# Normalised multi-head attention with a tanh feed-forward branch and residual output

A Trainium2 kernel in raw Bass, and a series of changes to it. Each change is traced through the code, then its result is given.

The kernel first turns and splits the weights into high and low parts, then normalises and projects 16 blocks of 512 tokens into q, k, v and a feed-forward result held in DRAM. The attention part runs 64 heads through four slots of `q_st`, `k_st` and `v_sb`: `heads` loops over 60 of them and unrolls the last four. For each head the PE forms scores, the scalar engine writes 16 tiles of exponentials into eight `probs` buffers, and the PE multiplies them with v. The row sums are built in two halves, `pool_sum` by GpSimd adds and `dma_sum` by a plain copy followed by accumulating DMAs (`join`), and `add_up` brings them together on the PE. In this part, semaphores with counts worked out mostly from the head and tile number order the engines and DMAs.

## The inputs

The reference program's inputs, by name, type and shape:

~~~text
L0_attn_query: float32 [4, 2048, 512]
L0_attn_mask: int32 [2, 1024]
L0_attn_q_w: float32 [512, 512]
L0_attn_q_b: float32 [512]
L0_attn_k_w: float32 [512, 512]
L0_attn_k_b: float32 [512]
L0_attn_v_w: float32 [512, 512]
L0_attn_v_b: float32 [512]
L0_attn_out_w: float32 [512, 512]
L0_attn_out_b: float32 [512]
L0_ffn_weight: float32 [512, 512]
L0_ffn_aux_weight1: float32 [512, 512]
L0_ffn_aux_weight2: float32 [512, 512]
L0_ffn_bias: float32 [512]
~~~

## The kernel

This version passes the check below.

~~~python
from contextlib import ExitStack
import concourse.bass as bass
from concourse import mybir
F32 = mybir.dt.float32
F32R = mybir.dt.float32r
ACT = mybir.ActivationFunctionType
ALU = mybir.AluOpType
AX = mybir.AxisListType
P = 128
BATCH, SEQ, DIM = 4, 2048, 512
HEADS = 16
DH = DIM // HEADS
CT = DIM // P
BLK = 512
JT = BLK // P
BLOCKS = BATCH * SEQ // BLK
TB = SEQ // BLK
EPS = 1e-5
SCALE = float(DH) ** -0.5
DMA = 16
PRIME = 16
KT = SEQ // P
QT = SEQ // P
QB = SEQ // BLK
ALL_HEADS = BATCH * HEADS
GROUP = 4
ROWS = 3 * DH
MROW = ROWS
PROBS = 8
SM_BANKS, ST_BANKS = 4, 3
UNITS = KT * QB
PER_TILE = UNITS // KT
AHEAD = 4
TURN_UNIT = 8
SUM_UNIT = 40
RECIP_UNIT = 56
CUT = 6
DMA_TILES = [1, 4, 7, 10, 13]
POOL_TILES = [kt for kt in range(KT) if kt not in DMA_TILES]
POOL_ADDS = len(POOL_TILES) - 1
JOINED = (len(DMA_TILES) - 1) * DMA
JOIN_AFTER = {2: 1, 4: 2, 6: 3, 8: 4}
SCALE_ADD = 7
RESULT_TILES = [8, 9]
PACK = SEQ // P
SM_TURN = [*range(TURN_UNIT), "max", *range(TURN_UNIT, SUM_UNIT), "sum", *range(SUM_UNIT, UNITS), None, None]
def sm_place(what):
    return SM_TURN.index(what) % SM_BANKS
def sm_before(what):
    slot = SM_TURN.index(what) - SM_BANKS
    while SM_TURN[slot] is None:
        slot -= SM_BANKS
    return SM_TURN[slot], int(slot < 0)
def st_slot(u):
    return u + (u >= 22) + (u >= 44)
def st_place(u):
    return st_slot(u) % ST_BANKS
def st_units_before(u):
    return next(v for v in range(u - 1, u - UNITS, -1) if st_place(v % UNITS) == st_place(u)) + 1
assert UNITS == 64 and len(SM_TURN) % SM_BANKS == 0 and st_slot(UNITS - 1) == 65
def adds_after(kt):
    return max(1, POOL_TILES.index(kt))
def build_weights(nc, ctx, w, dram, keep):
    with ExitStack() as own:
        sb = lambda name, shape, dt=F32: own.enter_context(nc.sbuf_tensor(name, shape, dt))
        sem = lambda name: own.enter_context(nc.semaphore(name))
        raw = {n: sb(f"raw_{n}", [P, CT, DIM]) for n in ("a1", "w", "a2", "q", "k", "v", "o")}
        a1_t, w_t, m1 = sb("a1_t", [P, CT, DIM]), sb("w_t", [P, CT, DIM]), sb("m1", [P, CT, DIM])
        o_hi, o_lo = sb("o_hi", [P, CT, DIM], F32R), sb("o_lo", [P, CT, DIM], F32R)
        bank = own.enter_context(nc.psum_tensor("w_bank", [P, 8, BLK], F32))
        loaded = {n: sem(f"loaded_{n}") for n in raw}
        ident_ready, bank_ready, high_ready, bank_free = sem("ident_ready"), sem("bank_ready"), sem("high_ready"), sem("bank_free")
        small_loaded, wo_stored = sem("small_loaded"), sem("wo_stored")
        split = {"q": 0, "k": 1, "v": 2}
        banks = [("turn", n, c) for n in ("a1", "w") for c in range(CT)]
        banks += [("m1", "m1", c) for c in range(CT)]
        banks += [("turn", n, c) for n in ("q", "k", "v", "o") for c in range(CT)]
        banks += [("ffn", "ffn", c) for c in range(CT)]
        plain = {"a1": a1_t, "w": w_t, "m1": m1}
        high = lambda n: o_hi if n == "o" else keep["w_hi"][:, split.get(n, 3)]
        low = lambda n: o_lo if n == "o" else keep["w_lo"][:, split.get(n, 3)]
        first_m1 = 2 * CT
        splits = [i for i, (_, n, _) in enumerate(banks) if n not in plain]
        block = own.enter_context(nc.Block())
        @block.sync
        def _(sp):
            for n in ("a1", "w", "a2", "q", "k", "v", "o"):
                sp.dma_start(raw[n][:], w[n].rearrange("(r p) c -> p r c", p=P)).then_inc(loaded[n], DMA)
            sp.wait_ge(bank_free, 2 * CT + CT + 4 * CT)
            sp.dma_start(dram["wo_hi"].rearrange("(r p) c -> p r c", p=P), o_hi[:].bitcast(F32)).then_inc(wo_stored, DMA)
            sp.dma_start(dram["wo_lo"].rearrange("(r p) c -> p r c", p=P), o_lo[:].bitcast(F32)).then_inc(wo_stored, DMA)
            sp.wait_ge(wo_stored, 2 * DMA)
        @block.gpsimd
        def _(pool):
            nc.gpsimd.memset(keep["ident"][:], 0.0).then_inc(ident_ready, 1)
            nc.gpsimd.memset(keep["ones"][:], 1.0)
            nc.gpsimd.memset(keep["power"][:], -0.5)
            pool.wait_ge(ident_ready, 1)
            nc.gpsimd.affine_select(out=keep["ident"][:], in_=keep["ident"][:], compare_op=ALU.not_equal, fill=1.0,
                                    base=0, pattern=[[-1, P]], channel_multiplier=1).then_inc(ident_ready, 1)
        @block.scalar
        def _(act):
            act.dma_start(keep["qk_bias"][:, 0], w["q_b"].rearrange("(g p) -> p g", p=P),
                          allow_slow_non_contiguous=True).then_inc(small_loaded, DMA)
            act.dma_start(keep["qk_bias"][:, 1], w["k_b"].rearrange("(g p) -> p g", p=P),
                          allow_slow_non_contiguous=True).then_inc(small_loaded, DMA)
            for i, n in enumerate(("v_b", "ffn_b", "o_b")):
                act.dma_start(keep["row_bias"][:, i], w[n].partition_broadcast(P)).then_inc(small_loaded, DMA)
            for i in splits:
                act.wait_ge(bank_ready, i + 1)
                _, n, c = banks[i]
                nc.scalar.activation(high(n)[:, c], bank[:, i % 8], ACT.Copy).then_inc(high_ready, 1)
            act.wait_ge(small_loaded, 5 * DMA)
        @block.vector
        def _(dve):
            for i, (_, n, c) in enumerate(banks):
                if n in plain:
                    dve.wait_ge(bank_ready, i + 1)
                    nc.vector.tensor_copy(plain[n][:, c], bank[:, i % 8]).then_inc(bank_free, 1)
                else:
                    dve.wait_ge(high_ready, splits.index(i) + 1)
                    nc.vector.tensor_tensor(low(n)[:, c], bank[:, i % 8], high(n)[:, c].bitcast(F32),
                                            ALU.subtract).then_inc(bank_free, 1)
        @block.tensor
        def _(pe):
            pe.wait_ge(ident_ready, 2)
            for i, (kind, n, c) in enumerate(banks):
                if i >= 8:
                    pe.wait_ge(bank_free, i - 7)
                if kind == "turn":
                    if c == 0:
                        pe.wait_ge(loaded[n], DMA)
                    for r in range(CT):
                        last = nc.tensor.transpose(bank[:, i % 8, r * P:(r + 1) * P], raw[n][:, r, c * P:(c + 1) * P],
                                                   keep["ident"][:])
                else:
                    left, right = (a1_t, raw["a2"]) if kind == "m1" else (w_t, m1)
                    if c == 0:
                        pe.wait_ge(bank_free, first_m1 if kind == "m1" else first_m1 + CT)
                        if kind == "m1":
                            pe.wait_ge(loaded["a2"], DMA)
                    for r in range(CT):
                        last = nc.tensor.matmul(bank[:, i % 8], left[:, r, c * P:(c + 1) * P], right[:, r],
                                                start=(r == 0), stop=(r == CT - 1))
                last.then_inc(bank_ready, 1)
def three_passes(nc, out, left_hi, left_lo, right_hi, right_lo):
    for c in range(CT):
        for n, (a, b) in enumerate(((left_hi, right_hi), (left_hi, right_lo), (left_lo, right_hi))):
            last = nc.tensor.matmul(out, a(c), b(c), start=(c == 0 and n == 0), stop=(c == CT - 1 and n == 2))
    return last
def load_head(eng, dram, h, q_stack, k_stack, v_head, loaded):
    rows = lambda t: dram[t][bass.ds(h * DH, DH), :]
    for stack, parts in ((q_stack, ("q_hi", "q_lo", "q_hi")), (k_stack, ("k_hi", "k_hi", "k_lo"))):
        for i, t in enumerate(parts):
            eng.dma_start(stack[i * DH:(i + 1) * DH, :].bitcast(F32), rows(t)).then_inc(loaded, DMA)
    v_rows = dram["v"][bass.ds((h // HEADS) * SEQ, SEQ), bass.ds((h % HEADS) * DH, DH)]
    eng.dma_start(v_head[:], v_rows.rearrange("(t p) d -> p t d", p=P)).then_inc(loaded, DMA)
def build_project(nc, x, dram, keep, first):
    with ExitStack() as own:
        sb = lambda name, shape, dt=F32: own.enter_context(nc.sbuf_tensor(name, shape, dt))
        sem = lambda name: own.enter_context(nc.semaphore(name))
        x_in = sb("x_in", [P, 2, JT, DIM])
        stats, mean_var, rstd = sb("stats", [P, JT, 6]), sb("mean_var", [P, JT, 2]), sb("rstd", [P, JT])
        xn = sb("xn", [P, JT, DIM])
        xt_hi, xt_lo = sb("xt_hi", [P, 2, CT, BLK], F32R), sb("xt_lo", [P, 2, CT, BLK], F32R)
        qk_hi, qk_lo = sb("qk_hi", [P, 2, CT, BLK], F32R), sb("qk_lo", [P, 2, CT, BLK], F32R)
        v_out, y_out = sb("v_out", [P, JT, DIM]), sb("y_out", [P, JT, DIM])
        turned = own.enter_context(nc.psum_tensor("turned", [P, CT, BLK], F32))
        RING = 4
        proj = own.enter_context(nc.psum_tensor("proj", [P, RING, BLK], F32))
        x_loaded = [sem("x_loaded0"), sem("x_loaded1")]
        stats_ready, mean_ready, var_ready, rstd_ready = sem("stats_ready"), sem("mean_ready"), sem("var_ready"), sem("rstd_ready")
        xn_ready, turned_ready, xt_hi_ready, xt_lo_ready = sem("xn_ready"), sem("turned_ready"), sem("xt_hi_ready"), sem("xt_lo_ready")
        proj_ready, hi_ready, proj_free = sem("proj_ready"), sem("hi_ready"), sem("proj_free")
        tanh_ready, half_y, y_ready = sem("tanh_ready"), sem("half_y"), sem("y_ready")
        qk_stored = [sem("q_stored"), sem("k_stored")]
        v_stored, y_stored = sem("v_stored"), sem("y_stored")
        UNITS = 2 * CT + 2 * JT
        def pairs(eng, body, ahead):
            with eng.Fori(0, BLOCKS // 2 - 1) as i:
                for par in range(2):
                    body(i * 2 + par, par, True)
            for par in range(2):
                body(BLOCKS - 2 + par, par, par == 0 or not ahead)
        block = own.enter_context(nc.Block())
        @block.sync
        def _(sp):
            tokens = lambda t, n: t[bass.ds(n * BLK, BLK), :].rearrange("(j p) c -> p j c", p=P)
            channels = lambda t, n: t[bass.ds((n // TB) * DIM, DIM), bass.ds((n % TB) * BLK, BLK)].rearrange(
                "(g p) t -> p g t", p=P)
            sp.sem_inc(x_loaded[0], PRIME)
            sp.sem_inc(x_loaded[1], PRIME)
            for s in (*qk_stored, v_stored, y_stored):
                sp.sem_inc(s, PRIME)
            for n in range(2):
                sp.dma_start(x_in[:, n], tokens(x, n)).then_inc(x_loaded[n], DMA)
            def body(n, par, ahead):
                for t, names in enumerate((("q_hi", "q_lo"), ("k_hi", "k_lo"))):
                    sp.wait_ge(proj_free, PRIME + n * UNITS + CT * (t + 1))
                    sp.dma_start(channels(dram[names[0]], n), qk_hi[:, t].bitcast(F32)).then_inc(qk_stored[t], DMA)
                    sp.dma_start(channels(dram[names[1]], n), qk_lo[:, t].bitcast(F32)).then_inc(qk_stored[t], DMA)
                sp.wait_ge(proj_free, PRIME + n * UNITS + 2 * CT + JT)
                sp.dma_start(tokens(dram["v"], n), v_out[:]).then_inc(v_stored, DMA)
                sp.wait_ge(y_ready, n * JT + JT)
                sp.dma_start(tokens(dram["y"], n), y_out[:]).then_inc(y_stored, DMA)
                if ahead:
                    sp.dma_start(x_in[:, par], tokens(x, n + 2)).then_inc(x_loaded[par], DMA)
            with sp.Fori(0, BLOCKS // 2 - 1) as i:
                for par in range(2):
                    body(i * 2 + par, par, True)
            for s in qk_stored:
                sp.wait_ge(s, PRIME + 2 * DMA * TB)
            sp.wait_ge(v_stored, PRIME + DMA * TB)
            load_head(sp, dram, 0, first["q_stack"], first["k_stack"], first["v_head"], first["loaded"])
            for par in range(2):
                body(BLOCKS - 2 + par, par, False)
            for s in qk_stored:
                sp.wait_ge(s, PRIME + 2 * DMA * BLOCKS)
            sp.wait_ge(v_stored, PRIME + DMA * BLOCKS)
            sp.wait_ge(y_stored, PRIME + DMA * BLOCKS)
        @block.gpsimd
        def _(pool):
            def deviation(n, par):
                pool.wait_ge(var_ready, n + 1)
                nc.gpsimd.tensor_tensor(rstd[:], rstd[:], keep["power"][:], ALU.pow).then_inc(rstd_ready, 1)
            def body(n, par, ahead):
                if ahead:
                    deviation(n + 1, 1 - par)
                for j in range(JT):
                    pool.wait_ge(tanh_ready, n * JT + j + 1)
                    nc.gpsimd.tensor_tensor(y_out[:, j], y_out[:, j], x_in[:, par, j], ALU.add).then_inc(half_y, 1)
                    pool.wait_ge(half_y, n * JT + j + 1)
                    nc.gpsimd.tensor_tensor(y_out[:, j], y_out[:, j], keep["row_bias"][:, 2], ALU.add).then_inc(y_ready, 1)
            deviation(0, 0)
            pairs(pool, body, True)
        @block.scalar
        def _(act):
            act.sem_inc(hi_ready, PRIME)
            def turn_high(n, par):
                for c in range(CT):
                    act.wait_ge(turned_ready, n * CT + c + 1)
                    nc.scalar.activation(xt_hi[:, par, c], turned[:, c], ACT.Copy).then_inc(xt_hi_ready, 1)
            def body(n, par, ahead):
                for t in range(2):
                    act.wait_ge(qk_stored[t], PRIME + n * (2 * DMA))
                    for g in range(CT):
                        u = t * CT + g
                        act.wait_ge(proj_ready, n * UNITS + u + 1)
                        nc.scalar.activation(qk_hi[:, t, g], proj[:, u % RING], ACT.Identity,
                                             bias=keep["qk_bias"][:, t, g:g + 1]).then_inc(hi_ready, 1)
                if ahead:
                    turn_high(n + 1, 1 - par)
                for j in range(JT):
                    act.wait_ge(proj_free, PRIME + n * UNITS + 2 * CT + JT + j + 1)
                    nc.scalar.activation(y_out[:, j], y_out[:, j], ACT.Tanh).then_inc(tanh_ready, 1)
            turn_high(0, 0)
            pairs(act, body, True)
        @block.vector
        def _(dve):
            dve.sem_inc(proj_free, PRIME)
            dve.sem_inc(xn_ready, PRIME)
            def moments(n, par):
                dve.wait_ge(x_loaded[par], PRIME + DMA * (n // 2 + 1))
                for j in range(JT):
                    last = nc.vector.bn_stats(stats[:, j], x_in[:, par, j])
                last.then_inc(stats_ready, 1)
            def aggregate(n):
                for j in range(JT):
                    last = nc.vector.bn_aggr(mean_var[:, j], stats[:, j])
                last.then_inc(mean_ready, 1)
                dve.wait_ge(mean_ready, n + 1)
                nc.vector.tensor_scalar(rstd[:], mean_var[:, :, 1], EPS, None, ALU.add).then_inc(var_ready, 1)
            def normalize(n, par):
                dve.wait_ge(rstd_ready, n + 1)
                for j in range(JT):
                    last = nc.vector.tensor_scalar(xn[:, j], x_in[:, par, j], mean_var[:, j, 0:1], rstd[:, j:j + 1],
                                                   ALU.subtract, ALU.mult)
                last.then_inc(xn_ready, 1)
            def turn_low(n, par):
                for c in range(CT):
                    dve.wait_ge(xt_hi_ready, n * CT + c + 1)
                    nc.vector.tensor_tensor(xt_lo[:, par, c], turned[:, c], xt_hi[:, par, c].bitcast(F32),
                                            ALU.subtract).then_inc(xt_lo_ready, 1)
            def body(n, par, ahead):
                for u in range(2 * CT):
                    t, g = divmod(u, CT)
                    if u == CT and ahead:
                        moments(n + 1, 1 - par)
                        dve.wait_ge(stats_ready, n + 2)
                    dve.wait_ge(hi_ready, PRIME + n * (2 * CT) + u + 1)
                    nc.vector.scalar_tensor_tensor(qk_lo[:, t, g], proj[:, u % RING], keep["qk_bias"][:, t, g:g + 1],
                                                   qk_hi[:, t, g].bitcast(F32), ALU.add,
                                                   ALU.subtract).then_inc(proj_free, 1)
                    if u == CT and ahead:
                        aggregate(n + 1)
                    if u == CT + 1 and ahead:
                        normalize(n + 1, 1 - par)
                if ahead:
                    turn_low(n + 1, 1 - par)
                for j in range(JT):
                    if j == 0:
                        dve.wait_ge(v_stored, PRIME + n * DMA)
                    u = 2 * CT + j
                    dve.wait_ge(proj_ready, n * UNITS + u + 1)
                    nc.vector.tensor_tensor(v_out[:, j], proj[:, u % RING], keep["row_bias"][:, 0],
                                            ALU.add).then_inc(proj_free, 1)
                for j in range(JT):
                    if j == 0:
                        dve.wait_ge(y_stored, PRIME + n * DMA)
                    u = 2 * CT + JT + j
                    dve.wait_ge(proj_ready, n * UNITS + u + 1)
                    nc.vector.tensor_tensor(y_out[:, j], proj[:, u % RING], keep["row_bias"][:, 1],
                                            ALU.add).then_inc(proj_free, 1)
            moments(0, 0)
            dve.wait_ge(stats_ready, 1)
            aggregate(0)
            normalize(0, 0)
            turn_low(0, 0)
            pairs(dve, body, True)
        @block.tensor
        def _(pe):
            w_hi, w_lo = keep["w_hi"], keep["w_lo"]
            def turn(n, par):
                pe.wait_ge(xn_ready, PRIME + n + 1)
                for c in range(CT):
                    for j in range(JT):
                        last = nc.tensor.transpose(turned[:, c, j * P:(j + 1) * P], xn[:, j, c * P:(c + 1) * P],
                                                   keep["ident"][:])
                    last.then_inc(turned_ready, 1)
            def body(n, par, ahead):
                pe.wait_ge(xt_lo_ready, n * CT + CT)
                x_hi = lambda c: xt_hi[:, par, c]
                x_lo = lambda c: xt_lo[:, par, c]
                for u in range(2 * CT):
                    t, g = divmod(u, CT)
                    pe.wait_ge(proj_free, PRIME + n * UNITS + u - RING + 1)
                    three_passes(nc, proj[:, u % RING], lambda c: w_hi[:, t, c, g * P:(g + 1) * P],
                                 lambda c: w_lo[:, t, c, g * P:(g + 1) * P], x_hi, x_lo).then_inc(proj_ready, 1)
                if ahead:
                    turn(n + 1, 1 - par)
                for u in range(2 * CT, UNITS):
                    t, j = divmod(u - 2 * CT, JT)
                    pe.wait_ge(proj_free, PRIME + n * UNITS + u - RING + 1)
                    three_passes(nc, proj[:, u % RING], lambda c: x_hi(c)[:, j * P:(j + 1) * P],
                                 lambda c: x_lo(c)[:, j * P:(j + 1) * P], lambda c: w_hi[:, 2 + t, c],
                                 lambda c: w_lo[:, 2 + t, c]).then_inc(proj_ready, 1)
            turn(0, 0)
            pairs(pe, body, True)
def build_attend(nc, dram, out, first):
    with ExitStack() as own:
        sb = lambda name, shape, dt=F32: own.enter_context(nc.sbuf_tensor(name, shape, dt))
        ps = lambda name, shape: own.enter_context(nc.psum_tensor(name, shape, F32))
        sem = lambda name: own.enter_context(nc.semaphore(name))
        q_st = [first["q_stack"]] + [sb(f"q_stack{r}", [P, SEQ], F32R) for r in range(1, GROUP)]
        k_st = [first["k_stack"]] + [sb(f"k_stack{r}", [P, SEQ], F32R) for r in range(1, GROUP)]
        v_sb = [first["v_head"]] + [sb(f"v_head{r}", [P, KT, DH]) for r in range(1, GROUP)]
        probs = [sb(f"probs{s}", [P, SEQ]) for s in range(PROBS)]
        pool_sum = [sb(f"pool_sum{s}", [P, SEQ]) for s in range(2)]
        dma_sum = [sb(f"dma_sum{s}", [P, SEQ]) for s in range(2)]
        ones, ident = sb("ones_att", [P, DH]), sb("ident_att", [P, P])
        part_max, row_max = sb("part_max", [P, UNITS]), sb("row_max", [P, QT])
        max_row = sb("max_row", [QT, P], F32R)
        pv_copy = [sb(f"pv_copy{s}", [P, BLK]) for s in range(2)]
        sum_copy = [sb(f"sum_copy{s}", [P, BLK]) for s in range(2)]
        sums_col, ratio_col, ratio = sb("sums_col", [P, PACK]), sb("ratio_col", [P, PACK]), sb("ratio", [P, BLK])
        ctx_out = [sb(f"ctx_out{s}", [P, BLK]) for s in range(2)]
        st_bank = ps("st_bank", [P, ST_BANKS, BLK])
        sm_bank = ps("sm_bank", [P, SM_BANKS, BLK])
        pv_bank = ps("pv_bank", [P, BLK])
        sum_bank, turn_bank = sm_bank[:, sm_place("sum")], sm_bank[0:QT, sm_place("max"), 0:P]
        consts_ready, ident_zero = sem("consts_ready"), sem("ident_zero")
        head_loaded = [first["loaded"]] + [sem(f"head_loaded{r}") for r in range(1, GROUP)]
        row_loaded = [sem(f"row_loaded{r}") for r in range(GROUP)]
        scores_ready, probs_ready, tile_used = sem("scores_ready"), sem("probs_ready"), sem("tile_used")
        max_scores_ready, max_scores_read = sem("max_scores_ready"), sem("max_scores_read")
        row_max_ready, turned_ready, max_row_ready = sem("row_max_ready"), sem("max_turned"), sem("max_row_ready")
        first_copied, join_due, joined = sem("first_copied"), sem("join_due"), sem("joined")
        pool_added, sums_ready, recip_ready, context_ready = sem("pool_added"), sem("sums_ready"), sem("recip_ready"), sem("context_ready")
        pv_copied, sums_copied = sem("pv_copied"), sem("sums_copied")
        sums_stored, sums_loaded, ratio_stored, ratio_loaded = sem("sums_stored"), sem("sums_loaded"), sem("ratio_stored"), sem("ratio_loaded")
        context_stored = [sem("context_stored0"), sem("context_stored1")]
        wo_hi, wo_lo = sb("wo_hi_sb", [P, CT, DIM], F32R), sb("wo_lo_sb", [P, CT, DIM], F32R)
        tiled = lambda t: t[:].rearrange("p (c t) -> p c t", c=CT)
        ctx_in = [tiled(q_st[0]).bitcast(F32), tiled(k_st[0]).bitcast(F32)]
        y_in = [tiled(pool_sum[0]), tiled(q_st[3]).bitcast(F32)]
        ctx_hi, ctx_lo = [tiled(q_st[2]), tiled(q_st[1])], [tiled(k_st[2]), tiled(k_st[1])]
        res = [tiled(probs[kt % PROBS]) for kt in RESULT_TILES]
        out_banks = [sm_bank[:, b] for b in range(SM_BANKS) if b != sm_place("sum")] + [st_bank[:, 0]]
        assert len(out_banks) == JT and BLK == DIM
        w_loaded = sem("wo_loaded")
        ctx_loaded, y_loaded = [sem("ctx_loaded0"), sem("ctx_loaded1")], [sem("y_loaded0"), sem("y_loaded1")]
        hi_ready, lo_ready, bank_ready, res_ready = sem("ctx_hi_ready"), sem("ctx_lo_ready"), sem("out_bank_ready"), sem("res_ready")
        stored = [sem("stored0"), sem("stored1")]
        HEAD_DMAS = 7
        CTX_DMAS = QB
        def heads(eng, body):
            with eng.Fori(0, ALL_HEADS // GROUP - 1) as i:
                after = eng.snap(i + 1)
                for r in range(GROUP):
                    body(i * GROUP + r, r, GROUP, after * GROUP + (r + 1 - GROUP))
            for r in range(GROUP):
                body(ALL_HEADS - GROUP + r, r, GROUP - 1 - r, ALL_HEADS - GROUP + r + 1)
        def block_pairs(eng, body):
            with eng.Fori(1, BLOCKS // 2 - 1) as i:
                for par in range(2):
                    body(i * 2 + par, par, True)
            for par in range(2):
                body(BLOCKS - 2 + par, par, False)
        block = own.enter_context(nc.Block())
        @block.sync
        def _(sp):
            for s in (*head_loaded, *row_loaded, *context_stored, *stored):
                sp.sem_inc(s, PRIME)
            sp.sem_inc(first_copied, PRIME)
            def load(h, r):
                load_head(sp, dram, h, q_st[r], k_st[r], v_sb[r], head_loaded[r])
            def load_row(h, r):
                sp.wait_ge(max_row_ready, h + 1)
                sp.dma_start(q_st[r][MROW:MROW + 1, :].bitcast(F32), max_row[:].bitcast(F32)).then_inc(row_loaded[r], DMA)
            def first_tile(h, r):
                sp.wait_ge(probs_ready, PRIME + h * UNITS + QB * (DMA_TILES[0] + 1))
                sp.dma_start(dma_sum[r % 2][:], probs[DMA_TILES[0] % PROBS][:]).then_inc(first_copied, DMA)
            def spread_ratios(h, r):
                sp.wait_ge(sums_copied, PRIME + h + 1)
                sp.dma_start(dram["sums"][r % 2:r % 2 + 1, :].rearrange("o (q t) -> (o q) t", q=QB),
                             sum_copy[r % 2][0:P:DH, :]).then_inc(sums_stored, DMA)
                sp.wait_ge(sums_stored, h * DMA + DMA)
                sp.dma_start(sums_col[:], dram["sums"][r % 2:r % 2 + 1, :].rearrange("o (p c) -> (o p) c", p=P)
                             ).then_inc(sums_loaded, DMA)
                sp.wait_ge(recip_ready, h + 1)
                sp.dma_start(dram["ratio"][r % 2:r % 2 + 1, :].rearrange("o (p c) -> (o p) c", p=P),
                             ratio_col[:]).then_inc(ratio_stored, DMA)
                sp.wait_ge(ratio_stored, h * DMA + DMA)
                for q in range(QB):
                    row = dram["ratio"][r % 2:r % 2 + 1, q * BLK:(q + 1) * BLK]
                    sp.dma_start(ratio[q * DH:(q + 1) * DH, :], row.broadcast_to([DH, BLK])).then_inc(ratio_loaded, DMA)
            def store(h, r):
                sp.wait_ge(context_ready, PRIME + h + 1)
                for q in range(QB):
                    sp.dma_start(dram["ctx"][bass.ds(h * DH, DH), q * BLK:(q + 1) * BLK],
                                 ctx_out[r % 2][q * DH:(q + 1) * DH, :]).then_inc(context_stored[r % 2], DMA)
            def load_context(n, par):
                src = dram["ctx"][bass.ds((n // TB) * DIM, DIM), bass.ds((n % TB) * BLK, BLK)]
                sp.dma_start(ctx_in[par], src.rearrange("(c p) t -> p c t", p=P)).then_inc(ctx_loaded[par], DMA)
            tokens = lambda t, n: t[bass.ds(n * BLK, BLK), :].rearrange("(j p) c -> p j c", p=P)
            def load_y(n, par):
                sp.dma_start(y_in[par], tokens(dram["y"], n)).then_inc(y_loaded[par], DMA)
            def store_result(n, par):
                sp.wait_ge(res_ready, PRIME + n * JT + JT)
                sp.dma_start(tokens(out, n), res[par]).then_inc(stored[par], DMA)
            for h in range(1, GROUP):
                load(h, h)
            load_row(0, 0)
            first_tile(0, 0)
            load_row(1, 1)
            def body(h, r, more, following):
                if more >= 1:
                    first_tile(following, (r + 1) % GROUP)
                if more == 0:
                    for n in range(2):
                        sp.wait_ge(lo_ready, n + 1)
                        load_context(n + 2, n)
                    load_y(1, 1)
                    store_result(0, 0)
                    load_y(2, 0)
                spread_ratios(h, r)
                if more >= 2:
                    load_row(following + 1, (r + 2) % GROUP)
                store(h, r)
                if not isinstance(h, int):
                    load(h + GROUP, r)
                elif more == 2:
                    sp.dma_start(wo_hi[:].bitcast(F32), dram["wo_hi"].rearrange("(r p) c -> p r c", p=P)).then_inc(w_loaded, DMA)
                    sp.dma_start(wo_lo[:].bitcast(F32), dram["wo_lo"].rearrange("(r p) c -> p r c", p=P)).then_inc(w_loaded, DMA)
                    for n in range(2):
                        load_context(n, n)
                elif more == 1:
                    load_y(0, 0)
            heads(sp, body)
            store_result(1, 1)
            load_y(3, 1)
            for s in context_stored:
                sp.wait_ge(s, PRIME + CTX_DMAS * DMA * ALL_HEADS // 2)
            def output(n, par, ahead):
                if ahead:
                    sp.wait_ge(lo_ready, n + 1)
                    load_context(n + 2, par)
                store_result(n, par)
                if ahead:
                    load_y(n + 2, par)
            block_pairs(sp, output)
            for s in stored:
                sp.wait_ge(s, PRIME + DMA * BLOCKS // 2)
        @block.gpsimd
        def _(pool):
            pool.sem_inc(pool_added, PRIME)
            pool.sem_inc(context_ready, PRIME)
            nc.gpsimd.memset(ident[:], 0.0).then_inc(ident_zero, 1)
            nc.gpsimd.memset(ones[:], 1.0).then_inc(consts_ready, 1)
            pool.wait_ge(ident_zero, 1)
            nc.gpsimd.affine_select(out=ident[:], in_=ident[:], compare_op=ALU.not_equal, fill=1.0, base=0,
                                    pattern=[[-1, P]], channel_multiplier=1).then_inc(consts_ready, 1)
            for r in range(GROUP):
                pool.wait_ge(consts_ready, 2 + r)
                nc.gpsimd.memset(k_st[r][MROW:MROW + 1, :].bitcast(F32), 1.0).then_inc(consts_ready, 1)
            def add(h, r, i):
                total, kt = pool_sum[r % 2], POOL_TILES[i + 1]
                if i == 0:
                    pool.wait_ge(sums_ready, PRIME + h - 1)
                pool.wait_ge(probs_ready, PRIME + h * UNITS + QB * (kt + 1))
                one = probs[POOL_TILES[0] % PROBS] if i == 0 else total
                if i:
                    pool.wait_ge(pool_added, PRIME + h * POOL_ADDS + i)
                nc.gpsimd.tensor_tensor(total[:], one[:], probs[kt % PROBS][:], ALU.add).then_inc(pool_added, 1)
            def join(h, r, j):
                if j == 1:
                    pool.wait_ge(first_copied, PRIME + h * DMA + DMA)
                else:
                    pool.wait_ge(joined, h * JOINED + (j - 1) * DMA)
                pool.sem_inc(join_due, 1)
                nc.gpsimd.dma_start(dma_sum[r % 2][:], probs[DMA_TILES[j] % PROBS][:],
                                    accum_op=ALU.add).then_inc(joined, DMA)
            def scale(h, r):
                pool.wait_ge(pv_copied, PRIME + h + 1)
                pool.wait_ge(ratio_loaded, h * (QB * DMA) + QB * DMA)
                pool.wait_ge(context_stored[r % 2], PRIME + (h // 2) * (CTX_DMAS * DMA))
                nc.gpsimd.tensor_tensor(ctx_out[r % 2][:], pv_copy[r % 2][:], ratio[:], ALU.mult).then_inc(context_ready, 1)
            def sum_up(h, r, i):
                add(h, r, i)
                if i in JOIN_AFTER:
                    join(h, r, JOIN_AFTER[i])
            for i in range(POOL_ADDS):
                sum_up(0, 0, i)
            def body(h, r, more, following):
                for i in range(POOL_ADDS):
                    if i == SCALE_ADD:
                        scale(h, r)
                    if more >= 1:
                        sum_up(following, (r + 1) % GROUP, i)
            heads(pool, body)
        @block.scalar
        def _(act):
            for s in (probs_ready, pv_copied, sums_copied):
                act.sem_inc(s, PRIME)
            def exps(h, kt):
                for q in range(QB):
                    if q == 0:
                        act.wait_ge(tile_used, PRIME + h * KT + kt - PROBS + 1)
                        old, back = ((kt - PROBS), 0) if kt >= PROBS else (kt - PROBS + KT, 1)
                        if old in POOL_TILES:
                            act.wait_ge(pool_added, PRIME + h * POOL_ADDS - back * POOL_ADDS + adds_after(old))
                        elif old == DMA_TILES[0]:
                            act.wait_ge(first_copied, PRIME + h * DMA + DMA)
                        elif not (back and isinstance(h, int) and h == 0):
                            act.wait_ge(joined, h * JOINED - back * JOINED + DMA_TILES.index(old) * DMA)
                    act.wait_ge(scores_ready, h * UNITS + kt * QB + q + 1)
                    nc.scalar.activation(probs[kt % PROBS][:, q * BLK:(q + 1) * BLK],
                                         st_bank[:, st_place(kt * QB + q)], ACT.Exp,
                                         scale=SCALE).then_inc(probs_ready, 1)
            def copy_bank(h, r, bank, copies, ready, value, copied):
                act.wait_ge(ready, value)
                act.wait_ge(context_ready, PRIME + h - 1)
                nc.scalar.activation(copies[r % 2][:], bank[:], ACT.Copy).then_inc(copied, 1)
            def copy_pv(h, r):
                copy_bank(h, r, pv_bank, pv_copy, tile_used, PRIME + h * KT + KT, pv_copied)
            def copy_sums(h, r):
                copy_bank(h, r, sum_bank, sum_copy, sums_ready, PRIME + h + 1, sums_copied)
            def high(n, par):
                act.wait_ge(ctx_loaded[par], (n // 2) * DMA + DMA)
                act.wait_ge(res_ready, PRIME + n * JT - JT)
                nc.scalar.activation(ctx_hi[par], ctx_in[par], ACT.Copy).then_inc(hi_ready, 1)
            for kt in range(CUT):
                exps(0, kt)
            def body(h, r, more, following):
                for kt in range(CUT, KT):
                    exps(h, kt)
                if more:
                    for kt in range(CUT):
                        exps(following, kt)
                        if kt == 1:
                            copy_pv(h, r)
                        if kt == CUT - 1:
                            copy_sums(h, r)
                else:
                    act.wait_ge(context_ready, PRIME + h)
                    high(0, 0)
                    copy_pv(h, r)
                    high(1, 1)
                    copy_sums(h, r)
            heads(act, body)
            for n in range(2, 4):
                high(n, n % 2)
            block_pairs(act, lambda n, par, ahead: high(n + 2, par) if ahead else None)
        @block.vector
        def _(dve):
            dve.sem_inc(max_scores_read, PRIME)
            dve.sem_inc(res_ready, PRIME)
            dve.sem_inc(row_max_ready, PRIME)
            def negate(s):
                dve.wait_ge(turned_ready, s + 1)
                nc.vector.tensor_scalar(max_row[:], turn_bank, -1.0, None,
                                        ALU.mult).then_inc(max_row_ready, 1)
            def recip(h):
                dve.wait_ge(sums_loaded, h * DMA + DMA)
                nc.vector.reciprocal(ratio_col[:], sums_col[:]).then_inc(recip_ready, 1)
            def maxima(s, units=True, old=True, new=True):
                for k in range(UNITS):
                    if k == TURN_UNIT and new:
                        negate(s - 1)
                    if units:
                        if k == 0:
                            dve.wait_ge(row_max_ready, PRIME + s)
                        dve.wait_ge(max_scores_ready, s * UNITS + k + 1)
                        nc.vector.tensor_reduce(part_max[:, k:k + 1], sm_bank[:, sm_place(k)], AX.X,
                                                ALU.max).then_inc(max_scores_read, 1)
                    if k == RECIP_UNIT and old:
                        recip(s - 2)
                if units:
                    dve.wait_ge(max_scores_read, PRIME + s * UNITS + UNITS)
                    nc.vector.tensor_reduce(row_max[:], part_max[:].rearrange("p (q b) -> p q b", b=QB), AX.X,
                                            ALU.max).then_inc(row_max_ready, 1)
            maxima(0, old=False, new=False)
            maxima(1, old=False)
            def low(n, par):
                dve.wait_ge(hi_ready, n + 1)
                nc.vector.tensor_tensor(ctx_lo[par], ctx_in[par], ctx_hi[par].bitcast(F32),
                                        ALU.subtract).then_inc(lo_ready, 1)
            def results(n, par):
                dve.wait_ge(y_loaded[par], (n // 2) * DMA + DMA)
                dve.wait_ge(stored[par], PRIME + (n // 2) * DMA)
                for j in range(JT):
                    dve.wait_ge(bank_ready, n * JT + j + 1)
                    nc.vector.tensor_tensor(res[par][:, j], out_banks[j], y_in[par][:, j],
                                            ALU.add).then_inc(res_ready, 1)
            def body(h, r, more, following):
                if more == 0:
                    low(0, 0)
                    low(1, 1)
                    dve.wait_ge(tile_used, PRIME + h * KT + KT)
                    dve.wait_ge(pool_added, PRIME + h * POOL_ADDS + adds_after(RESULT_TILES[1]))
                    results(0, 0)
                    recip(h)
                    low(2, 0)
                    results(1, 1)
                else:
                    maxima(following + 1, units=more >= 2)
            heads(dve, body)
            def output(n, par, ahead):
                if ahead or par == 0:
                    low(n + 1, 1 - par)
                results(n, par)
            block_pairs(dve, output)
        @block.tensor
        def _(pe):
            pe.sem_inc(tile_used, PRIME)
            pe.sem_inc(sums_ready, PRIME)
            def max_scores(s, r, k):
                q, b = divmod(k, QB)
                if k == 0:
                    pe.wait_ge(head_loaded[r], PRIME + (s // GROUP) * (HEAD_DMAS * DMA) + HEAD_DMAS * DMA)
                old, back = sm_before(k)
                if old == "max":
                    pe.wait_ge(max_row_ready, s)
                elif old == "sum":
                    pe.wait_ge(sums_copied, PRIME + s - 1)
                else:
                    pe.wait_ge(max_scores_read, PRIME + s * UNITS - back * UNITS + old + 1)
                nc.tensor.matmul(sm_bank[:, sm_place(k)], q_st[r][0:ROWS, q * P:(q + 1) * P],
                                 k_st[r][0:ROWS, b * BLK:(b + 1) * BLK], start=True,
                                 stop=True).then_inc(max_scores_ready, 1)
            def turn_max(s, s_next=True):
                pe.wait_ge(row_max_ready, PRIME + s + 1)
                if s_next:
                    pe.wait_ge(max_scores_read, PRIME + s * UNITS + UNITS + sm_before("max")[0] + 1)
                nc.tensor.transpose(turn_bank, row_max[:], ident[:]).then_inc(turned_ready, 1)
            def scores(h, r, kt, q):
                u = kt * QB + q
                if u == 0:
                    pe.wait_ge(row_loaded[r], PRIME + (h // GROUP) * DMA + DMA)
                pe.wait_ge(probs_ready, PRIME + h * UNITS + st_units_before(u))
                nc.tensor.matmul(st_bank[:, st_place(u)], k_st[r][0:ROWS + 1, kt * P:(kt + 1) * P],
                                 q_st[r][0:ROWS + 1, q * BLK:(q + 1) * BLK], start=True,
                                 stop=True).then_inc(scores_ready, 1)
            def spread(bank, left, right, start, stop):
                for q in range(QB):
                    last = nc.tensor.matmul(bank[q * DH:(q + 1) * DH, :], left, right[:, q * BLK:(q + 1) * BLK],
                                            start=start, stop=stop)
                return last
            def use(h, r, kt):
                if kt == 0:
                    pe.wait_ge(pv_copied, PRIME + h)
                pe.wait_ge(probs_ready, PRIME + h * UNITS + QB * (kt + 1))
                tile = probs[kt % PROBS]
                spread(pv_bank, v_sb[r][:, kt], tile, kt == 0, kt == KT - 1).then_inc(tile_used, 1)
            def add_up(h, r, more):
                if more >= 2:
                    pe.wait_ge(max_scores_read, PRIME + h * UNITS + 2 * UNITS + sm_before("sum")[0] + 1)
                pe.wait_ge(joined, h * JOINED + JOINED)
                spread(sum_bank, ones[:], dma_sum[r % 2], True, False)
                pe.wait_ge(pool_added, PRIME + h * POOL_ADDS + POOL_ADDS)
                spread(sum_bank, ones[:], pool_sum[r % 2], False, True).then_inc(sums_ready, 1)
            def both_scores(h, r, kt, following, more):
                if kt < KT - AHEAD:
                    s, ahead, k0 = following, 1, PER_TILE * (kt + AHEAD)
                else:
                    s, ahead, k0 = following + 1, 2, PER_TILE * (kt - KT + AHEAD)
                if k0 == TURN_UNIT and more >= 1:
                    turn_max(following, more >= 2)
                for q in range(QB):
                    if more >= ahead:
                        max_scores(s, (r + ahead) % GROUP, k0 + q)
                    scores(h, r, kt, q)
            for k in range(UNITS):
                max_scores(0, 0, k)
            pe.wait_ge(consts_ready, 2 + GROUP)
            for k in range(AHEAD * PER_TILE):
                if k == TURN_UNIT:
                    turn_max(0)
                max_scores(1, 1, k)
            for p in range(CUT // 2):
                both_scores(0, 0, 2 * p, 1, 2)
                both_scores(0, 0, 2 * p + 1, 1, 2)
                if p:
                    use(0, 0, 2 * p - 2)
                    use(0, 0, 2 * p - 1)
            def body(h, r, more, following):
                r1 = (r + 1) % GROUP
                for p in range(CUT // 2, KT // 2):
                    both_scores(h, r, 2 * p, following, more)
                    both_scores(h, r, 2 * p + 1, following, more)
                    use(h, r, 2 * p - 2)
                    use(h, r, 2 * p - 1)
                if more >= 1:
                    for p in range(CUT // 2):
                        both_scores(following, r1, 2 * p, following + 1, more - 1)
                        both_scores(following, r1, 2 * p + 1, following + 1, more - 1)
                        if p == 0:
                            use(h, r, KT - 2)
                            use(h, r, KT - 1)
                        else:
                            use(following, r1, 2 * p - 2)
                            use(following, r1, 2 * p - 1)
                        if p == CUT // 2 - 1:
                            add_up(h, r, more)
                else:
                    use(h, r, KT - 2)
                    use(h, r, KT - 1)
            def output(n, par, ahead):
                pe.wait_ge(lo_ready, n + 1)
                for j in range(JT):
                    pe.wait_ge(res_ready, PRIME + n * JT + j - JT + 1)
                    three_passes(nc, out_banks[j], lambda c: ctx_hi[par][:, c, j * P:(j + 1) * P],
                                 lambda c: ctx_lo[par][:, c, j * P:(j + 1) * P], lambda c: wo_hi[:, c],
                                 lambda c: wo_lo[:, c]).then_inc(bank_ready, 1)
            heads(pe, body)
            pe.wait_ge(w_loaded, 2 * DMA)
            pe.wait_ge(max_row_ready, ALL_HEADS)
            output(0, 0, True)
            add_up(ALL_HEADS - 1, (ALL_HEADS - 1) % GROUP, 0)
            output(1, 1, True)
            block_pairs(pe, output)
def build_program(nc, x, w, out):
    x, out = x.flatten_outer_dims(), out.flatten_outer_dims()
    scratch = lambda name, shape: nc.dram_tensor(name, shape, F32, kind="Internal").ap()
    dram = {n: scratch(f"s_{n}", [BATCH * DIM, SEQ]) for n in ("q_hi", "q_lo", "k_hi", "k_lo", "ctx")}
    dram |= {n: scratch(f"s_{n}", [BATCH * SEQ, DIM]) for n in ("v", "y")}
    dram |= {n: scratch(f"s_{n}", [DIM, DIM]) for n in ("wo_hi", "wo_lo")}
    dram |= {n: scratch(f"s_{n}", [2, SEQ]) for n in ("sums", "ratio")}
    with ExitStack() as outer, ExitStack() as ctx:
        sb = lambda name, shape, dt=F32: outer.enter_context(nc.sbuf_tensor(name, shape, dt))
        first = {
            "q_stack": sb("q_stack0", [P, SEQ], F32R), "k_stack": sb("k_stack0", [P, SEQ], F32R),
            "v_head": sb("v_head0", [P, KT, DH]), "loaded": outer.enter_context(nc.semaphore("head_loaded0")),
        }
        sb = lambda name, shape, dt=F32: ctx.enter_context(nc.sbuf_tensor(name, shape, dt))
        keep = {
            "ident": sb("ident", [P, P]), "ones": sb("ones", [P, DH]), "power": sb("power", [P, JT]),
            "qk_bias": sb("qk_bias", [P, 2, CT]), "row_bias": sb("row_bias", [P, 3, DIM]),
            "w_hi": sb("w_hi", [P, 4, CT, DIM], F32R), "w_lo": sb("w_lo", [P, 4, CT, DIM], F32R),
        }
        build_weights(nc, ctx, w, dram, keep)
        build_project(nc, x, dram, keep, first)
        ctx.close()
        build_attend(nc, dram, out, first)
_NAMES = {
    "x": "L0_attn_query", "q": "L0_attn_q_w", "q_b": "L0_attn_q_b", "k": "L0_attn_k_w", "k_b": "L0_attn_k_b",
    "v": "L0_attn_v_w", "v_b": "L0_attn_v_b", "o": "L0_attn_out_w", "o_b": "L0_attn_out_b",
    "w": "L0_ffn_weight", "a1": "L0_ffn_aux_weight1", "a2": "L0_ffn_aux_weight2", "ffn_b": "L0_ffn_bias",
}
def kernel(**inputs):
    import numpy as np
    import concourse.bacc as bacc
    from concourse.bass_utils import run_bass_kernel_spmd
    nc = bacc.Bacc("TRN2", target_bir_lowering=False, num_devices=1)
    arrays, given = {}, {}
    for short, name in _NAMES.items():
        a = np.ascontiguousarray(inputs[name])
        arrays[f"in_{short}"] = a
        given[short] = nc.dram_tensor(f"in_{short}", a.shape, mybir.dt.from_np(a.dtype), kind="ExternalInput").ap()
    x = given.pop("x")
    out = nc.dram_tensor("out_0", x.shape, F32, kind="ExternalOutput").ap()
    build_program(nc, x, given, out)
    r = run_bass_kernel_spmd(nc, [arrays], core_ids=[0])
    return r.results[0]["out_0"]
~~~

## The check

Each version is built for the chip and then run in the instruction-level simulator with its race detector on. The run must end, and the outputs must be finite and agree with the reference within bounds. A version can fail by a data race (a PSUM bank conflict among them), a semaphore race, a deadlock, NaN or inf, wrong values, a read of memory that it has not written, or a refusal by the build. The simulator fills memory that was never written with NaN and refuses most reads of bytes that still belong to an earlier tile.

## Change 1, to the kernel above

~~~diff
--- before.py
+++ after.py
@@ -540,7 +540,7 @@
             heads(pool, body)
         @block.scalar
         def _(act):
-            for s in (probs_ready, pv_copied, sums_copied):
+            for s in (probs_ready, pv_copied, sums_copied, first_copied):
                 act.sem_inc(s, PRIME)
             def exps(h, kt):
                 for q in range(QB):
~~~

The change has the scalar block also add PRIME to first_copied, which the sync block already primes. Two things are to be checked: whether the waits on first_copied in join and exps can pass only after first_tile's copy into dma_sum has landed, and whether the additions that the two engines and the copies make to first_copied are ordered against those waits.

`first_tile` copies the first DMA tile into `dma_sum[r % 2]` and adds `DMA` = 16 to `first_copied`; `join` then accumulates into that buffer with `accum_op=ALU.add`. For head 0, `pool.wait_ge(first_copied, PRIME + h * DMA + DMA)` asks for 16 + 0 + 16 = 32, one prime and one landed copy. With `sp.sem_inc(first_copied, PRIME)` and the scalar loop both adding 16, the count is 32 with no copy landed.

SP's addition stands ahead of its DMAs. ACT's stands ahead of `exps(0, kt)`, and `first_tile` waits for `probs_ready` to hold eight results of `exps`, so both primes are in before the copy is issued. Pool reaches the first join after the add of tile 5 and issues it while the copy may still be writing `dma_sum[0]`.

An accumulating DMA reads its destination, and the Trainium skill ("DMA: Bandwidth & Descriptors") gives only the completion semaphore as order between DMAs, so this read races with the copy's write. The same early pass lets `exps(0, 9)` overwrite the copy's source, but the join needs tiles only through 5 and can be met first.

Verdict: it fails with a data race.

Result: the version failed with a data race.

~~~text
RaceCondition: Single-core race (core 0)
READ(dma_sum0) without proper synchronization with prior op WRITE(dma_sum0) that updates first_copied to 48, but this READ only waited on first_copied >= 32. Both are SDMA packets (numbered per (queue, engine) ring, over the whole run, in the order their producers registered them): prior is packets on HWDGE queue of SP (qSPDynamicHW) engines 0,1,2,3,4,5,6,7,8,9,10,11,12,13,14,15 (#150 on engine 0); current is packets on SWDGE queue 0 (qPoolDynamic) engines 0,1,2,3,4,5,6,7,8,9,10,11,12,13,14,15 (#0 on engine 0): different DMA queues, and nothing but a waited semaphore orders packets across queu [cut]
[cut]
~~~

## Change 2, to the kernel above

~~~diff
--- before.py
+++ after.py
@@ -35,13 +35,13 @@
 SUM_UNIT = 40
 RECIP_UNIT = 56
 CUT = 6
-DMA_TILES = [1, 4, 7, 10, 13]
+DMA_TILES = [0, 2, 5, 8, 10, 13]
 POOL_TILES = [kt for kt in range(KT) if kt not in DMA_TILES]
 POOL_ADDS = len(POOL_TILES) - 1
 JOINED = (len(DMA_TILES) - 1) * DMA
-JOIN_AFTER = {2: 1, 4: 2, 6: 3, 8: 4}
+JOIN_AFTER = {0: 1, 2: 2, 4: 3, 6: 4, 7: 5}
 SCALE_ADD = 7
-RESULT_TILES = [8, 9]
+RESULT_TILES = [9, 11]
 PACK = SEQ // P
 SM_TURN = [*range(TURN_UNIT), "max", *range(TURN_UNIT, SUM_UNIT), "sum", *range(SUM_UNIT, UNITS), None, None]
 def sm_place(what):
~~~

The change gives DMA_TILES six tiles starting at tile 0, re-spaces the joins in JOIN_AFTER, and moves RESULT_TILES to 9 and 11. Two things are to be checked: whether res in probs is written only after the last reads of tiles 9 and 11, and whether a head's first join is issued only after the previous head's last join has been counted in joined.

`res` is `probs[9 % 8]` and `probs[11 % 8]`. `POOL_TILES` becomes [1, 3, 4, 6, 7, 9, 11, 12, 14, 15], so `adds_after(RESULT_TILES[1])` is 6, and the sixth add reads tile 11, after tile 9's. The vector engine also waits for `tile_used` at `PRIME + h * KT + KT`, and neither tile is in `DMA_TILES`, so `results` writes after the last reads.

`JOINED` is 5 × 16 = 80. Joins 2 to 5 wait on `joined`; with `j == 1` only `first_copied` is awaited. Head 0's fifth join is issued after add 7. Pool then does add 8 and head 1's add 0, which needs tile 3 and a `sums_ready` already primed, and issues head 1's first join. `exps(1, 2)` has waited only for four joins, so the fifth can still be in flight.

`exps(1, 5)` replaces tile 13 and waits for `joined` at 80 - 80 + 80. Each join's 16 DMA engines add 1 apiece, and the Trainium skill ("DMA: Bandwidth & Descriptors") warns that two DMAs sharing a semaphore can fill a count together. The wait does not prove the fifth join has read `probs[5]`.

Verdict: it fails with a semaphore race.

Result: the version failed with a semaphore race.

~~~text
SemaphoreRace: Activation (I-3908) waits for semaphore $153 joined >= 80, which can be met by Pool (I-2860) (incremented it to 80) and also by Pool (I-2890) (incremented it to 96): on hardware the wait may pass after either.
~~~

## Change 3, to the kernel above

~~~diff
--- before.py
+++ after.py
@@ -35,13 +35,14 @@
 SUM_UNIT = 40
 RECIP_UNIT = 56
 CUT = 6
-DMA_TILES = [1, 4, 7, 10, 13]
+LOAD_AT = [6, 7, 9, 10, 12, 13, 15]
+DMA_TILES = [0, 2, 5, 8, 10, 13]
 POOL_TILES = [kt for kt in range(KT) if kt not in DMA_TILES]
 POOL_ADDS = len(POOL_TILES) - 1
 JOINED = (len(DMA_TILES) - 1) * DMA
-JOIN_AFTER = {2: 1, 4: 2, 6: 3, 8: 4}
+JOIN_AFTER = {0: 1, 2: 2, 4: 3, 6: 4, 7: 5}
 SCALE_ADD = 7
-RESULT_TILES = [8, 9]
+RESULT_TILES = [9, 11]
 PACK = SEQ // P
 SM_TURN = [*range(TURN_UNIT), "max", *range(TURN_UNIT, SUM_UNIT), "sum", *range(SUM_UNIT, UNITS), None, None]
 def sm_place(what):
@@ -148,13 +149,17 @@
         for n, (a, b) in enumerate(((left_hi, right_hi), (left_hi, right_lo), (left_lo, right_hi))):
             last = nc.tensor.matmul(out, a(c), b(c), start=(c == 0 and n == 0), stop=(c == CT - 1 and n == 2))
     return last
+PARTS = ("q_hi", "q_lo", "q_hi", "k_hi", "k_hi", "k_lo", "v")
+def load_part(eng, dram, h, i, q_stack, k_stack, v_head, loaded):
+    if PARTS[i] == "v":
+        v_rows = dram["v"][bass.ds((h // HEADS) * SEQ, SEQ), bass.ds((h % HEADS) * DH, DH)]
+        eng.dma_start(v_head[:], v_rows.rearrange("(t p) d -> p t d", p=P)).then_inc(loaded, DMA)
+    else:
+        stack, row = (q_stack if i < 3 else k_stack), (i % 3) * DH
+        eng.dma_start(stack[row:row + DH, :].bitcast(F32), dram[PARTS[i]][bass.ds(h * DH, DH), :]).then_inc(loaded, DMA)
 def load_head(eng, dram, h, q_stack, k_stack, v_head, loaded):
-    rows = lambda t: dram[t][bass.ds(h * DH, DH), :]
-    for stack, parts in ((q_stack, ("q_hi", "q_lo", "q_hi")), (k_stack, ("k_hi", "k_hi", "k_lo"))):
-        for i, t in enumerate(parts):
-            eng.dma_start(stack[i * DH:(i + 1) * DH, :].bitcast(F32), rows(t)).then_inc(loaded, DMA)
-    v_rows = dram["v"][bass.ds((h // HEADS) * SEQ, SEQ), bass.ds((h % HEADS) * DH, DH)]
-    eng.dma_start(v_head[:], v_rows.rearrange("(t p) d -> p t d", p=P)).then_inc(loaded, DMA)
+    for i in range(len(PARTS)):
+        load_part(eng, dram, h, i, q_stack, k_stack, v_head, loaded)
 def build_project(nc, x, dram, keep, first):
     with ExitStack() as own:
         sb = lambda name, shape, dt=F32: own.enter_context(nc.sbuf_tensor(name, shape, dt))
@@ -411,15 +416,11 @@
         def _(sp):
             for s in (*head_loaded, *row_loaded, *context_stored, *stored):
                 sp.sem_inc(s, PRIME)
-            sp.sem_inc(first_copied, PRIME)
             def load(h, r):
                 load_head(sp, dram, h, q_st[r], k_st[r], v_sb[r], head_loaded[r])
             def load_row(h, r):
                 sp.wait_ge(max_row_ready, h + 1)
                 sp.dma_start(q_st[r][MROW:MROW + 1, :].bitcast(F32), max_row[:].bitcast(F32)).then_inc(row_loaded[r], DMA)
-            def first_tile(h, r):
-                sp.wait_ge(probs_ready, PRIME + h * UNITS + QB * (DMA_TILES[0] + 1))
-                sp.dma_start(dma_sum[r % 2][:], probs[DMA_TILES[0] % PROBS][:]).then_inc(first_copied, DMA)
             def spread_ratios(h, r):
                 sp.wait_ge(sums_copied, PRIME + h + 1)
                 sp.dma_start(dram["sums"][r % 2:r % 2 + 1, :].rearrange("o (q t) -> (o q) t", q=QB),
@@ -448,14 +449,11 @@
             def store_result(n, par):
                 sp.wait_ge(res_ready, PRIME + n * JT + JT)
                 sp.dma_start(tokens(out, n), res[par]).then_inc(stored[par], DMA)
-            for h in range(1, GROUP):
+            for h in range(1, GROUP - 1):
                 load(h, h)
             load_row(0, 0)
-            first_tile(0, 0)
             load_row(1, 1)
             def body(h, r, more, following):
-                if more >= 1:
-                    first_tile(following, (r + 1) % GROUP)
                 if more == 0:
                     for n in range(2):
                         sp.wait_ge(lo_ready, n + 1)
@@ -467,9 +465,7 @@
                 if more >= 2:
                     load_row(following + 1, (r + 2) % GROUP)
                 store(h, r)
-                if not isinstance(h, int):
-                    load(h + GROUP, r)
-                elif more == 2:
+                if more == 2:
                     sp.dma_start(wo_hi[:].bitcast(F32), dram["wo_hi"].rearrange("(r p) c -> p r c", p=P)).then_inc(w_loaded, DMA)
                     sp.dma_start(wo_lo[:].bitcast(F32), dram["wo_lo"].rearrange("(r p) c -> p r c", p=P)).then_inc(w_loaded, DMA)
                     for n in range(2):
@@ -515,6 +511,8 @@
             def join(h, r, j):
                 if j == 1:
                     pool.wait_ge(first_copied, PRIME + h * DMA + DMA)
+                    if not (isinstance(h, int) and h == 0):
+                        pool.wait_ge(joined, h * JOINED)
                 else:
                     pool.wait_ge(joined, h * JOINED + (j - 1) * DMA)
                 pool.sem_inc(join_due, 1)
@@ -540,7 +538,7 @@
             heads(pool, body)
         @block.scalar
         def _(act):
-            for s in (probs_ready, pv_copied, sums_copied):
+            for s in (probs_ready, pv_copied, sums_copied, first_copied):
                 act.sem_inc(s, PRIME)
             def exps(h, kt):
                 for q in range(QB):
@@ -557,6 +555,9 @@
                     nc.scalar.activation(probs[kt % PROBS][:, q * BLK:(q + 1) * BLK],
                                          st_bank[:, st_place(kt * QB + q)], ACT.Exp,
                                          scale=SCALE).then_inc(probs_ready, 1)
+            def first_tile(h, r):
+                act.wait_ge(probs_ready, PRIME + h * UNITS + QB * (DMA_TILES[0] + 1))
+                act.dma_start(dma_sum[r % 2][:], probs[DMA_TILES[0] % PROBS][:]).then_inc(first_copied, DMA)
             def copy_bank(h, r, bank, copies, ready, value, copied):
                 act.wait_ge(ready, value)
                 act.wait_ge(context_ready, PRIME + h - 1)
@@ -571,12 +572,20 @@
                 nc.scalar.activation(ctx_hi[par], ctx_in[par], ACT.Copy).then_inc(hi_ready, 1)
             for kt in range(CUT):
                 exps(0, kt)
+                if kt == DMA_TILES[0] + 1:
+                    first_tile(0, 0)
+            def load(h, r, i):
+                load_part(act, dram, h, i, q_st[r], k_st[r], v_sb[r], head_loaded[r])
             def body(h, r, more, following):
                 for kt in range(CUT, KT):
                     exps(h, kt)
+                    if kt in LOAD_AT and more >= GROUP - 1:
+                        load(h + GROUP - 1, (r + GROUP - 1) % GROUP, LOAD_AT.index(kt))
                 if more:
                     for kt in range(CUT):
                         exps(following, kt)
+                        if kt == DMA_TILES[0] + 1:
+                            first_tile(following, (r + 1) % GROUP)
                         if kt == 1:
                             copy_pv(h, r)
                         if kt == CUT - 1:
~~~

The change uses six DMA_TILES, makes the first join wait on joined, and moves first_tile and the in-loop head loads to the scalar queue, spread over LOAD_AT. Two things are to be checked: whether q_st, k_st and v_sb of the refilled slot are fully read before load_part overwrites them, and whether add_up has read dma_sum before first_tile rewrites it.

During head h, `load(h + GROUP - 1, (r + GROUP - 1) % GROUP, ...)` refills the slot of head h - 1. Parts 0 to 5 write q and k rows 0 to 95, and part 0 follows `exps(h, 6)`, which waited for `scores_ready` above h * 64, so every score matmul of head h - 1 is done; its `max_scores` came earlier still, since the row maximum feeds those scores. `v_sb` is part 6, after `exps(h, 15)`, which waited for `tile_used` at `PRIME` + 16h + 8, past the last `use` of head h - 1. Heads 0 to 60 meet `more >= GROUP - 1`, so heads 3 to 63 are each loaded once.

`first_tile(h)` rewrites the `dma_sum` of head h - 2. On the same scalar queue, `copy_sums(h - 2)` comes earlier and waits for `sums_ready` at `PRIME + h - 1`. That increment sits on the last matmul of `add_up(h - 2)`, after the matmuls that read `dma_sum`, and the Trainium skill ("TensorE: Matmul & The Clock Gate") states that matmuls complete in program order. Only the scalar block primes `first_copied`, so its waits still count one landed copy per head. In `join`, the new wait on `joined` at `h * JOINED` holds each later head's first join until every earlier head's joins have landed.

Verdict: it passes the check.

Result: the version passed the check.

## Change 4, on top of change 3

~~~diff
--- before.py
+++ after.py
@@ -399,7 +399,7 @@
         HEAD_DMAS = 7
         CTX_DMAS = QB
         def heads(eng, body):
-            with eng.Fori(0, ALL_HEADS // GROUP - 1) as i:
+            with nc.Fori(0, ALL_HEADS // GROUP - 1, engines=[eng.engine], hint_back_edge=True) as i:
                 after = eng.snap(i + 1)
                 for r in range(GROUP):
                     body(i * GROUP + r, r, GROUP, after * GROUP + (r + 1 - GROUP))
@@ -416,11 +416,15 @@
         def _(sp):
             for s in (*head_loaded, *row_loaded, *context_stored, *stored):
                 sp.sem_inc(s, PRIME)
+            sp.sem_inc(first_copied, PRIME)
             def load(h, r):
                 load_head(sp, dram, h, q_st[r], k_st[r], v_sb[r], head_loaded[r])
             def load_row(h, r):
                 sp.wait_ge(max_row_ready, h + 1)
                 sp.dma_start(q_st[r][MROW:MROW + 1, :].bitcast(F32), max_row[:].bitcast(F32)).then_inc(row_loaded[r], DMA)
+            def first_tile(h, r):
+                sp.wait_ge(probs_ready, PRIME + h * UNITS + QB * (DMA_TILES[0] + 1))
+                sp.dma_start(dma_sum[r % 2][:], probs[DMA_TILES[0] % PROBS][:]).then_inc(first_copied, DMA)
             def spread_ratios(h, r):
                 sp.wait_ge(sums_copied, PRIME + h + 1)
                 sp.dma_start(dram["sums"][r % 2:r % 2 + 1, :].rearrange("o (q t) -> (o q) t", q=QB),
~~~

The change builds the loop in heads with nc.Fori and hint_back_edge, and puts a PRIME addition to first_copied and a first_tile definition into the sync block. Two things are to be checked: whether the loop still gives each engine the same values of i, and whether the waits on first_copied in join and exps hold until first_tile's copy into dma_sum has landed.

`heads` still takes `0, ALL_HEADS // GROUP - 1`, 15 trips, on `eng.engine` alone. `i * GROUP + r` gives heads 0 to 59 and `after * GROUP + (r + 1 - GROUP)` the next one, so the loop keeps its values.

In the version it starts from, the scalar block already primes `first_copied` with 16 and issues `first_tile` itself. The new `sp.sem_inc(first_copied, PRIME)` adds another 16, while the sync block's new `first_tile` is defined and never called. For head 0, `pool.wait_ge(first_copied, PRIME + h * DMA + DMA)` asks for 32, and the two primes alone make 32.

ACT issues the copy into `dma_sum[0]` after `exps(0, 1)`. Pool's add 0 waits for tile 3, after which `JOIN_AFTER` issues the first join. That shows the copy was issued, not that it landed; the only wait meant to show landing is already met, and the extra `joined` wait skips head 0. The accumulating DMA reads `dma_sum[0]` while the copy may still write it. `exps(0, 8)` could likewise overwrite the copy's source too early, but the join follows tile 3 and can be met first.

Verdict: it fails with a data race.

Result: the version failed with a data race.

~~~text
RaceCondition: Single-core race (core 0)
READ(dma_sum0) without proper synchronization with prior op WRITE(dma_sum0) that updates first_copied to 48, but this READ only waited on first_copied >= 32. Both are SDMA packets (numbered per (queue, engine) ring, over the whole run, in the order their producers registered them): prior is packets on HWDGE queue of Activation (qActDynamicHW) engines 0,1,2,3,4,5,6,7,8,9,10,11,12,13,14,15 (#5 on engine 0); current is packets on SWDGE queue 0 (qPoolDynamic) engines 0,1,2,3,4,5,6,7,8,9,10,11,12,13,14,15 (#0 on engine 0): different DMA queues, and nothing but a waited semaphore orders packets acro [cut]
[cut]
~~~

## Change 5, to the kernel above

~~~diff
--- before.py
+++ after.py
@@ -35,13 +35,13 @@
 SUM_UNIT = 40
 RECIP_UNIT = 56
 CUT = 6
-DMA_TILES = [1, 4, 7, 10, 13]
+DMA_TILES = [0, 2, 5, 8, 10, 13]
 POOL_TILES = [kt for kt in range(KT) if kt not in DMA_TILES]
 POOL_ADDS = len(POOL_TILES) - 1
 JOINED = (len(DMA_TILES) - 1) * DMA
-JOIN_AFTER = {2: 1, 4: 2, 6: 3, 8: 4}
+JOIN_AFTER = {0: 1, 2: 2, 4: 3, 6: 4, 7: 5}
 SCALE_ADD = 7
-RESULT_TILES = [8, 9]
+RESULT_TILES = [9, 11]
 PACK = SEQ // P
 SM_TURN = [*range(TURN_UNIT), "max", *range(TURN_UNIT, SUM_UNIT), "sum", *range(SUM_UNIT, UNITS), None, None]
 def sm_place(what):
@@ -515,6 +515,8 @@
             def join(h, r, j):
                 if j == 1:
                     pool.wait_ge(first_copied, PRIME + h * DMA + DMA)
+                    if not (isinstance(h, int) and h == 0):
+                        pool.wait_ge(joined, h * JOINED)
                 else:
                     pool.wait_ge(joined, h * JOINED + (j - 1) * DMA)
                 pool.sem_inc(join_due, 1)
~~~

The change uses six DMA_TILES with a new JOIN_AFTER and RESULT_TILES, and makes each head's first join after head 0 wait for joined to reach h * JOINED. Two things are to be checked: whether that wait is always reached and covers exactly the earlier heads' joins, and whether each join reads its tile of probs only after exps has written it.

`JOINED` is 5 × 16 = 80, and `JOIN_AFTER` gives each head five joins in Pool's program. All of head h - 1's joins stand ahead of `join(h, r, 1)`, and their tiles are already written, so they land without anything later on Pool and `joined` reaches 80h. No join of head h is issued yet, so 80h means exactly the earlier heads. Later joins wait for 80h + 16(j - 1), which leaves one join in flight at a time, and each count that `exps` or `add_up` awaits has a single source. Only the prologue passes the integer 0 and skips the new wait; no earlier join exists there.

`POOL_TILES` is [1, 3, 4, 6, 7, 9, 11, 12, 14, 15]. Adds 0, 2, 4, 6 and 7 first wait for `probs_ready` through tiles 3, 6, 9, 12 and 14, and the joins behind them read tiles 2, 5, 8, 10 and 13. ACT raises `probs_ready` tile by tile, so each join's tile is written. Before a slot is reused, `exps` waits for that join: tile 10 waits for 80h + 16 before replacing tile 2.

Verdict: it passes the check.

Result: the version passed the check.
